# A change to a kernel

A Trainium2 kernel in raw Bass. Each change is traced through the code before it is run; then its result is given, and at the end why.

## The inputs

From the reference program:

~~~python
kernel_name = 'mk_adaln_d4_jaxref_r8_0e7e2c'
~~~

The reference program's inputs, by name, type and shape:

~~~text
L0_attn_x: float32 [2, 1024, 128]
L0_attn_time_decay: float32 [128]
L0_attn_time_first: float32 [128]
L0_attn_time_mix_k: float32 [1, 1, 128]
L0_attn_time_mix_v: float32 [1, 1, 128]
L0_attn_time_mix_r: float32 [1, 1, 128]
L0_attn_W_key: float32 [128, 128]
L0_attn_W_value: float32 [128, 128]
L0_attn_W_receptance: float32 [128, 128]
L0_attn_W_output: float32 [128, 128]
L0_ffn_ln1_g: float32 [128]
L0_ffn_ln1_b: float32 [128]
L0_ffn_w1: float32 [512, 128]
L0_ffn_b1: float32 [512]
L0_ffn_ln2_g: float32 [512]
L0_ffn_ln2_b: float32 [512]
L0_ffn_w2: float32 [128, 512]
L0_ffn_b2: float32 [128]
L0_c: float32 [2, 128]
L0_wmod: float32 [128, 768]
L1_attn_Wq: float32 [128, 128]
L1_attn_Wv: float32 [128, 128]
L1_attn_Wg: float32 [128, 128]
L1_attn_Wo: float32 [128, 128]
L1_attn_beta: float32 [16]
L1_attn_ln_gamma: float32 [128]
L1_attn_ln_beta: float32 [128]
L1_ffn_router_w: float32 [8, 128]
L1_ffn_router_b: float32 [8]
L1_ffn_expert_w: float32 [8, 128, 128]
L1_ffn_expert_b: float32 [8, 128]
L1_c: float32 [2, 128]
L1_wmod: float32 [128, 768]
L2_attn_w_in: float32 [384, 128]
L2_attn_w_out: float32 [128, 128]
L2_ffn_Wg: float32 [8, 128]
L2_ffn_W1: float32 [8, 256, 128]
L2_ffn_W2: float32 [8, 256, 128]
L2_ffn_W3: float32 [8, 128, 256]
L2_c: float32 [2, 128]
L2_wmod: float32 [128, 768]
L3_attn_W_qkv: float32 [768, 128]
L3_attn_W_proj: float32 [128, 256]
L3_attn_lambda_q1: float32 [8]
L3_attn_lambda_q2: float32 [8]
L3_attn_lambda_k1: float32 [8]
L3_attn_lambda_k2: float32 [8]
L3_ffn_W_r: float32 [128, 128]
L3_ffn_W_k: float32 [128, 128]
L3_ffn_W_v: float32 [128, 128]
L3_ffn_mu_r: float32 [128]
L3_ffn_mu_k: float32 [128]
L3_c: float32 [2, 128]
L3_wmod: float32 [128, 768]
~~~

## The kernel

This version passes the check below. Parts that the changes do not touch are left out, as marked.

~~~python
from contextlib import ExitStack
import numpy as np
import concourse.bass as bass
from concourse import mybir
F32 = mybir.dt.float32
BF16 = mybir.dt.bfloat16
F16 = mybir.dt.float16
ALU = mybir.AluOpType
ACT = mybir.ActivationFunctionType
AX = mybir.AxisListType
P = 128
B, SEQ, C = 2, 1024, 128
TOK = B * SEQ
NT = TOK // P
CH = 512
NCH = TOK // CH
TPC = CH // P
# ... lines 18 to 21 left out
HEADS, HD = 16, 8
# ... lines 23 to 28 left out
WEIGHTS = {
    0: [("wmod", 6 * C), ("key", C), ("value", C), ("recept", C), ("out", C), ("w1", H1), ("w2", H1)],
    1: [("wmod", 6 * C), ("q", C), ("v", C), ("g", C), ("out", C), ("router", E), ("expert", E * C)],
    2: [("wmod", 6 * C), ("q", C), ("k", C), ("v", C), ("out", C), ("router", E),
        ("w1", E * HE), ("w2", E * HE), ("w3", E * HE)],
    3: [("wmod", 6 * C), ("q0", C), ("q1", C), ("k0", C), ("k1", C), ("v", 2 * C), ("out", 2 * C),
        ("wr", C), ("wk", C), ("wv", C)],
}
COLUMNS = [("c", 8), ("decay", 1), ("first", 1), ("mix_k", 1), ("mix_v", 1), ("mix_r", 1), ("ln1_g", 1),
           ("ln1_b", 1), ("ln2_g", 4), ("ln2_b", 4), ("b2", 1), ("beta", 1), ("gamma", 1), ("lnb", 1),
           ("mu_r", 1), ("mu_k", 1)]
def places(items):
    at, out = 0, {}
    for name, width in items:
        out[name] = (at, width)
        at += width
    return out, at
PAIRS_Q = [0, 1, 2, 0, 1, 0]
PAIRS_K = [0, 0, 0, 1, 1, 2]
ROWS = HD * len(PAIRS_Q)
# ... lines 49 to 56 stand in the diff
        self.name, self.heads, self.width, self.causal, self.groups = name, heads, width, causal, groups
        self.max_rows = ROWS + (3 if causal else 0)
        self.all_rows = self.max_rows + 3
        self.strip = 32 if 3 * (width + 1) <= 32 else 64
        self.obanks = SLOTS * self.strip // P
        self.batches = []
        for pos in range(2):
            for qc in range(CPB):
                for kt in range(0, TPC * (qc + 1) if causal else QT, 2):
                    self.batches.append((qc, pos, kt, max(0, kt - TPC * qc) * P if causal else 0))
        self.nbatch = len(self.batches)
        self.nsteps = SLOTS * self.nbatch
        self.ends = [b for b in range(self.nbatch)
                     if b + 1 == self.nbatch or self.batches[b + 1][0:2] != self.batches[b][0:2]]
        uses = []
        for b in range(self.nbatch):
            uses += [("step", SLOTS * b + sl) for sl in range(SLOTS)]
            uses += [("turn", j) for j, e in enumerate(self.ends) if b == e + 2]
        uses += [("turn", j) for j, e in enumerate(self.ends) if e + 2 >= self.nbatch]
        assert len(uses) % 2 == 0
        self.pair = {use: k % 2 for k, use in enumerate(uses)}
        self.before = {use: uses[k - 2] for k, use in enumerate(uses)}
        self.pieces = []
        for pos in range(2):
            for qt in range(QT):
                for sl in range(SLOTS):
                    keys = P * (qt + 1) if causal else SEQ
# ... lines 84 to 91 stand in the diff
    return pos if u == 0 else 1 - pos
A2 = Attention("a2", 8, HD, True, 4)
A3 = Attention("a3", 4, 2 * HD, False, 8)
def adaln_stack(nc, x_in, w_in, columns_in, rows_in, expertb_in, ident_in, rope_in, masks_in, alibi_in,
                ones_in, out):
    wplace = {layer: places(items)[0] for layer, items in WEIGHTS.items()}
    wwidth = {layer: places(items)[1] - 6 * C for layer, items in WEIGHTS.items()}
    col_at, ncols = places(COLUMNS)
    with ExitStack() as ctx:
        def sb(name, shape, dt=F32):
            return ctx.enter_context(nc.sbuf_tensor(name, shape, dt))
        def sem(name):
            return ctx.enter_context(nc.semaphore(name))
        x_tok = sb("x_tok", [P, NT, C])
        xn = sb("xn", [P, NT, C])
        hT = sb("hT", [P, B, SEQ + 1])
        hF = hT[:].rearrange("p b s -> p (b s)")[:, 0:TOK]
        work = sb("work", [P, 12 * TOK])
        w02 = sb("w02", [P, wwidth[2]])
        w13 = sb("w13", [P, wwidth[1] + wwidth[3]])
        cols = sb("cols", [P, ncols])
        rowc = sb("rowc", [P, H1 + 2 * E + 4 * HD])
        expertb = sb("expertb", [E, C])
        ident = sb("ident", [P, P])
        ident16 = sb("ident16", [P, P], BF16)
        mask16 = sb("mask16", [P, 3 * P], BF16)
        ones = sb("ones", [P, P])
        mod = sb("mod", [P, 4, 6, B])
        modx = sb("modx", [P, 4, 2, B])
        silc = sb("silc", [P, 8])
        stats = sb("stats", [P, NT, 6])
        mv = sb("mv", [P, NT, 2])
        var = sb("var", [P, NT])
        rstd = sb("rstd", [P, NT])
        mhalf = sb("mhalf", [P, NT])
        lift = sb("lift", [P, 1])
        small = sb("small", [P, 64])
        route = sb("route", [P, 8, NT * E])
        rone = sb("rone", [P, 6, NT])
        mcol = sb("mcol", [P, SETS * QT, 2])
# ... lines 132 to 139 stand in the diff
        ps = ctx.enter_context(nc.psum_tensor("ps", [P, 8, CH], F32))
        def arr(n):
            return work[:, n * TOK:(n + 1) * TOK]
        def w(layer, name):
            at, width = wplace[layer][name]
            at -= 6 * C
            if layer in (0, 2):
                return w02[:, at:at + width]
            at += wwidth[1] if layer == 3 else 0
            return w13[:, at:at + width]
        def col(name, j=0):
            at = col_at[name][0] + j
            return cols[:, at:at + 1]
# ... lines 153 to 156 left out
        def dram(name, shape, dt=F32):
            return nc.dram_tensor(name, shape, dt, kind="Internal").ap()
        gates1 = dram("gates1", [NT, E, P])
        gates2 = dram("gates2", [NT, E, P])
        qd2 = dram("qd2", [1, A2.groups, 3, A2.heads * HD, SEQ], BF16)
        kd2 = dram("kd2", [1, A2.groups, 3, A2.heads * HD, SEQ], BF16)
        qd3 = dram("qd3", [2, A3.groups, 3, A3.heads * HD, SEQ], BF16)
        kd3 = dram("kd3", [2, A3.groups, 3, A3.heads * HD, SEQ], BF16)
        S = {}
        def s(name):
            if name not in S:
                S[name] = sem(name)
            return S[name]
# ... lines 170 to 187 stand in the diff
        OUT_MM = {"a0": 0, "b0": 1, "a1": 2, "b1": 3, "a2": 4, "a3": 5, "b3": 6}
        def hid(n):
            return work[:, TOK + (n % 8) * H1:TOK + (n % 8 + 1) * H1]
        def hid_T(c):
            return arr(3 + c % 2).rearrange("p (j t) -> p j t", j=4)
# ... lines 193 to 197 left out
        def o_tile(a, t, hf):
            at = ((t // QT * halves_of(a) + hf) * QT + t % QT) * P
            return otok[:, at:at + P]
        def halves_of(a):
            return 1 if a.causal else 2
        def wkv_temp(b, k):
            n = 4 * b + k
            if n < 4:
                return work[:, 9 * TOK + n * SEQ:9 * TOK + (n + 1) * SEQ]
            if n < 6:
                return xn[:].rearrange("p t c -> p (t c)")[:, (n - 4) * SEQ:(n - 3) * SEQ]
            return work[:, 768:768 + SEQ] if n == 6 else work[:, 9 * TOK - SEQ:9 * TOK]
        def wkv_state(k):
            at = 5 * TOK + k * B * (SEQ + 1)
# ... lines 212 to 226 stand in the diff
        def tok(c):
            return slice(c * CH, (c + 1) * CH)
        def h_chunk(c, shift=0):
            b, o = c // CPB, (c % CPB) * CH
            return hT[:, b, 1 + o - shift:1 + o - shift + CH]
        def attention_transfers(sp, a, qd, kd):
            n = a.name
            narr = 1 if a.causal else 2
            per_b = a.groups // B
            rows = a.heads * HD
            units = [(ar, c) for c in range(NCH) for ar in range(2 * narr)]
            for unit, (ar, c) in enumerate(units):
                b, o = c // CPB, (c % CPB) * CH
                dst = (qd, kd)[ar // narr]
                sp.wait_ge(s(n + "_parts"), unit + 1)
                for hg in range(per_b):
                    sp.dma_start(dst[ar % narr, per_b * b + hg, :, :, o:o + CH].rearrange("p r t -> r p t"),
                                 parts_ring(unit % 4)[rows * hg:rows * (hg + 1)]).then_inc(s(f"{n}_st{unit % 4}"), 16)
            for slot in range(4):
                sp.wait_ge(s(f"{n}_st{slot}"), 16 * per_b * (len(units) // 4))
            for u in range(2):
                for i in range(2):
                    r = HALF * i + ROWS
                    if a.causal:
                        sp.dma_start(qs[r:r + 3, u].rearrange("p n t -> p (n t)"), ones_in).then_inc(s(n + "_ones"), 16)
                        sp.dma_start(ks[r + 3:r + 6, u].rearrange("p n t -> p (n t)"), ones_in).then_inc(s(n + "_ones"), 16)
                    else:
                        sp.dma_start(ks[r:r + 3, u].rearrange("p n t -> p (n t)"), ones_in).then_inc(s(n + "_ones"), 16)
            va, vg = group_v(a)
            vflat = va.rearrange("p g k n d -> p g (k n d)")
            def load(g, u, pos):
                i = half_of(u, pos)
                r = HALF * i
                half, first = (0, SLOTS * HD * i) if a.causal else (i, 0)
                for stack, src, pairs in ((qs, qd, PAIRS_Q), (ks, kd, PAIRS_K)):
                    for j, part in enumerate(pairs):
                        sp.dma_start(stack[r + HD * j:r + HD * (j + 1), u],
                                     src[half, bass.ds(g, 1), part, first:first + SLOTS * HD, :].rearrange(
                                         "g (n d) t -> (g d) n t", d=HD)).then_inc(s(f"{n}_ld{u}{i}"), 16)
                if a.causal:
                    head = a.heads * (g % 2) + SLOTS * i
                    sp.dma_start(ks[r + ROWS:r + ROWS + 3, u], alibi_in[:, head:head + SLOTS, :]
                                 ).then_inc(s(f"{n}_ld{u}{i}"), 16)
            def load_v(g, u):
                sp.dma_start(vg[u].rearrange("p k n d -> p (k n d)"), vflat[:, bass.ds(g, 1)].rearrange("p g n -> p (g n)")
# ... lines 272 to 278 left out
            for u in range(2):
                for pos in range(2):
                    load(u, u, pos)
# ... lines 282 to 285 left out
            def loads_beside(g, u, following, second):
                if second:
                    sp.wait_ge(s(n + "_pv"), g * a.nbatch + a.nbatch // 2 + 2)
# ... lines 289 to 291 left out
                if second:
                    sp.wait_ge(s(n + "_pv"), (g + 1) * a.nbatch + 2)
                    load(g + 2, u, 1)
                    load_v(g + 2, u)
            def pair(g):
# ... lines 297 to 305 left out
        def _(sp):
# ... lines 307 to 314 left out
            sp.dma_start(rowc[:], rows_in.to_broadcast([P, H1 + 2 * E + 4 * HD])).then_inc(s("ld_w0"), 16)
# ... lines 316 to 324 left out
            for e in range(E):
                sp.dma_start(arr(e).rearrange("p (t k) -> p t k", k=P),
                             gates1[:, e, :].rearrange("t (u k) -> u t k", u=1).to_broadcast([P, NT, P])
# ... lines 328 to 333 left out
            for e in range(E):
                sp.dma_start(arr(e).rearrange("p (t k) -> p t k", k=P),
                             gates2[:, e, :].rearrange("t (u k) -> u t k", u=1).to_broadcast([P, NT, P])
                             ).then_inc(s("ld_gates"), 16)
            sp.wait_ge(s("x_upd"), NCH * (OUT["b2"] + 1))
# ... lines 339 to 345 left out
        def value_products(pe, a, wv, width):
            if not a.causal:
                pe.wait_ge(s("rope_read"), 2 * NCH)
            for t in range(NT):
                if t >= 2:
                    pe.wait_ge(s(a.name + "_vrest"), t - 1)
                pe.matmul(ps[:, 6 + t % 2, 0:width], hF[:, t * P:(t + 1) * P], wv, start=True,
# ... lines 353 to 359 stand in the diff
                ahead = 1 if a.before[use] in list(a.before)[-2:] and use in list(a.before)[:2] else 0
                if kind == "step":
                    pe.wait_ge(s(n + "_exp"), (g - ahead) * ns + k + 3)
                else:
                    pe.wait_ge(s(n + "_oread"), (g - ahead) * 4 + k + 2)
            def piece(g, u, m):
                pos, sl, qt, pc, keys = a.pieces[m]
                i = half_of(u, pos)
                lo = HALF * i
                if m == 0:
                    wait_loaded(g, u, half_of(u, 0))
                    if not (isinstance(g, int) and g == 0):
                        pe.wait_ge(s(n + "_msplit"), g)
                if m == np_ // 2:
                    wait_loaded(g, u, half_of(u, 1))
                bank = ps[:, 4 + m % 2, 0:keys]
                pe.wait_ge(s(n + "_mx"), g * np_ + m + 1)
                diag = a.causal and (pc + 1) * CH >= P * (qt + 1)
                last = pe.matmul(bank, qs[lo:lo + a.max_rows, u, sl, qt * P:(qt + 1) * P],
                                 ks[lo:lo + a.max_rows, u, sl, pc * CH:pc * CH + keys], start=True, stop=not diag)
                if diag:
                    last = pe.matmul(ps[:, 4 + m % 2, keys - P:keys], ident16[:], mask16[:, 2 * P:3 * P],
# ... lines 382 to 384 left out
                pe.wait_ge(s(n + "_neg"), g + 1)
                pe.transpose(ps[:, 4, 0:P], negm[:], ident[:]).then_inc(s(n + "_mturn"), 1)
            def scores(g, u, beta, sl):
                qc, pos, kt, f = a.batches[beta]
# ... lines 389 to 395 stand in the diff
                                     qs[lo:lo + a.all_rows, u, sl, qc * CH + f:(qc + 1) * CH], start=True, stop=not diag)
                    if diag and h == 0:
                        last = pe.matmul(ps[:, bank, f:f + P], ident16[:], mask16[:, P:2 * P], start=False, stop=True)
# ... lines 399 to 423 stand in the diff
                for b2 in range(a.obanks):
                    for t in range(TPC):
                        last = pe.transpose(ps[:, 2 * a.pair["turn", j] + b2, t * P:(t + 1) * P],
                                            side(j % 2)[:, b2 * CH + t * P:b2 * CH + (t + 1) * P], ident[:])
                last.then_inc(s(n + "_oturn"), 1)
            def main(g, u, following):
                pe.wait_ge(s(n + "_mld"), 96 * (g + 1))
                if isinstance(g, int):
# ... lines 432 to 434 left out
                for beta in range(nb):
                    for sl in range(SLOTS):
                        k = SLOTS * beta + sl
                        scores(g, u, beta, sl)
# ... lines 439 to 452 stand in the diff
            def wait_loaded(g, u, i):
                if isinstance(g, int):
                    pe.wait_ge(s(f"{n}_ld{u}{i}"), 16 * a.loads * (g // 2 + 1))
                else:
                    pe.wait_ge(s(f"{n}_ld{u}{i}"), g * (8 * a.loads) + (16 - 8 * u) * a.loads)
            pe.sem_inc(s(n + "_pv"), 2)
            pe.sem_inc(s(n + "_oturn"), 2)
            pe.wait_ge(s(n + "_ones"), 16 * (8 if a.causal else 4))
# ... lines 461 to 463 left out
            def pair(g, last):
                main(g, 0, True)
                main(g + 1, 1, not last)
            if a.groups > 4:
                with pe.Fori(0, a.groups // 2 - 1) as it:
                    pair(it * 2, False)
            else:
                pair(0, False)
            pair(a.groups - 2, True)
        def attention_turns(pe, a):
            n = a.name
            halves = 1 if a.causal else 2
            pe.wait_ge(s(n + "_odone"), (4 if a.causal else 2) * a.groups)
# ... lines 477 to 485 left out
        def _(pe):
# ... lines 487 to 518 left out
            for layer in range(4):
                for j in range(6):
                    at = (layer * 6 + j) * B
# ... lines 522 to 528 left out
            for c in range(NCH):
                pe.wait_ge(s("hT"), NCH * LN["a0"] + c + 1)
                for j, name in enumerate(("key", "value", "recept")):
# ... lines 532 to 536 left out
                    bank = ps[:, 4 + n % 4, :]
# ... lines 538 to 578 left out
            for c in range(NCH):
# ... lines 580 to 582 left out
                for j, name in enumerate(("v", "q", "g")):
                    n = 3 * c + j
                    if n >= 4:
                        for which in range(3):
                            if (n - 4) % 3 == which:
                                pe.wait_ge(s(("l1_state", "l1_y", "l1_gate")[which]), (n - 4) // 3 + 1)
                    pe.matmul(ps[:, 4 + n % 4, :], w(1, name), hF[:, tok(c)], start=True, stop=True).then_inc(s("vqg_mm"), 1)
# ... lines 590 to 620 left out
            for c in range(NCH):
                for j, name in enumerate(("q", "k")):
# ... lines 623 to 625 left out
                    pe.matmul(ps[:, 4 + n % 2, :], w(2, name), hF[:, tok(c)], start=True, stop=True).then_inc(s("qk2_mm"), 1)
# ... lines 627 to 647 left out
            with pe.Fori(0, NCH) as cc:
                pe.wait_ge(s("out_scaled"), NCH * OUT["b2"] + cc)
# ... lines 650 to 674 left out
            def out_a3(c, bank):
                pe.wait_ge(s("a3_ctx"), 2 * c + 2)
                pe.matmul(bank, w(3, "out")[:, 0:C], arr(0)[:, tok(c)], start=True, stop=False)
                return pe.matmul(bank, w(3, "out")[:, C:2 * C], arr(1)[:, tok(c)], start=False, stop=True)
# ... lines 679 to 681 left out
            for c in range(NCH):
                pe.wait_ge(s("hT"), NCH * LN["b3"] + c + 1)
                for j in range(2):
# ... lines 685 to 687 left out
                    pe.matmul(ps[:, 4 + n % 4, :], arr(4)[:, 2 * j * C:(2 * j + 1) * C], h_chunk(c), start=True, stop=False)
                    pe.matmul(ps[:, 4 + n % 4, :], arr(4)[:, (2 * j + 1) * C:(2 * j + 2) * C], h_chunk(c, 1), start=False,
                              stop=True).then_inc(s("cm_mm"), 1)
            def out_b3(c, bank):
                pe.wait_ge(s("cm_sq"), c + 1)
                return pe.matmul(bank, w(3, "wv"), arr(2)[:, tok(c)], start=True, stop=True)
            outputs("b3", out_b3)
        def first_part(act, a, unit, src, scale, _):
            n = a.name
            if unit >= 4:
                act.wait_ge(s(f"{n}_st{unit % 4}"), 16 * (a.groups // B) * (unit // 4))
            act.activation(parts_ring(unit % 4)[:, 0, :], src, ACT.Copy, scale=scale).then_inc(s(n + "_p1"), 1)
        def values(act, a):
            n = a.name
# ... lines 702 to 709 stand in the diff
            nb, ns = a.nbatch, a.nsteps
            def copy_out(g, j):
                act.wait_ge(s(n + "_pv"), g * nb + a.ends[j] + 3)
                act.wait_ge(s(n + "_oturn"), g * 4 + j + 1)
                act.activation(side(j % 2)[:, 0:a.obanks * CH], ps[:, 6:6 + a.obanks, :].rearrange("p b q -> p (b q)"), ACT.Copy
                               ).then_inc(s(n + "_ocopy"), 1)
            def main(g):
                for beta, (qc, pos, kt, f) in enumerate(a.batches):
                    for sl in range(SLOTS):
                        k = SLOTS * beta + sl
                        act.wait_ge(s(n + "_sc"), g * ns + k + 1)
                        act.wait_ge(s(n + "_pv"), g * nb + beta + 1)
                        bank = 2 * a.pair["step", k]
                        act.activation(pslots[:, k % 8, :, f:CH], ps[:, bank:bank + 2, f:CH], ACT.Exp, bias=lift[:]
                                       ).then_inc(s(n + "_exp"), 1)
                    if beta - 1 in a.ends:
                        copy_out(g, a.ends.index(beta - 1))
                copy_out(g, 3)
            act.sem_inc(s(n + "_exp"), 2)
            act.sem_inc(s(n + "_ocopy"), 1)
            for slot in range(4):
                act.wait_ge(s(f"{n}_st{slot}"), 16 * (a.groups // B) * halves_of(a) * 2)
            if a.groups > 4:
                with act.Fori(0, a.groups // 2) as it:
# ... lines 734 to 738 left out
        def contexts(act, a):
            n = a.name
            for k in range(halves_of(a) * NCH):
                c, hf = k // halves_of(a), k % halves_of(a)
                act.wait_ge(s(n + "_cturn"), k + 1)
                act.activation(arr(hf)[:, tok(c)], ps[:, 4 + k % 2, :], ACT.Copy).then_inc(s(n + "_ctx"), 1)
        @block.scalar
        def _(act):
# ... lines 747 to 765 left out
            act.activation(small[:, 18:19], col("beta"), ACT.Sigmoid).then_inc(s("start_made"), 1)
# ... lines 767 to 827 left out
            with act.Fori(0, NCH) as cc:
# ... lines 829 to 835 left out
                act.activation(arr(11)[:, bass.ds(cc * CH, CH)], ps[:, 0, :], ACT.Copy, scale=small[:, bass.ds(cc + 28, 1)]
# ... lines 837 to 840 left out
            for n in range(2 * NCH):
                for i in range(2):
                    act.wait_ge(s("roped"), 2 * n + i + 1)
                    first_part(act, A3, 2 * n + i, roped(2 * n + i), HD ** -0.5 if n % 2 == 0 else 1.0, 4)
# ... lines 845 to 848 left out
                scaled("a3", c)
            modulated(3, "b", h_chunk)
            for c in range(NCH):
                act.wait_ge(s("cm_mm"), 2 * c + 1)
# ... lines 853 to 865 stand in the diff
            dve.scalar_tensor_tensor(out=arr(11)[:, tok(c)], in0=ps[:, c % 2, :], scalar=mod[:, 3, 5, c // CPB:c // CPB + 1],
                                     in1=arr(0)[:, tok(c)], op0=ALU.mult, op1=ALU.mult).then_inc(s("out_scaled"), 1)
        def other_parts(dve, a, unit, src, scale):
            n = a.name
            ring = parts_ring(unit % 4)
            dve.wait_ge(s(n + "_p1"), unit + 1)
            dve.scalar_tensor_tensor(out=rest(unit), in0=src, scalar=scale, in1=ring[:, 0, :], op0=ALU.mult, op1=ALU.subtract
# ... lines 873 to 876 left out
            dve.tensor_tensor(ring[:, 2, :], rest(unit), ring[:, 1, :], ALU.subtract).then_inc(s(n + "_parts"), 1)
        def maxima(dve, a):
            n = a.name
            nb, ns, np_ = a.nbatch, a.nsteps, a.npieces
            for t in range(NT):
# ... lines 882 to 892 stand in the diff
                pos, sl, qt, pc, keys = a.pieces[m]
                dve.wait_ge(s(n + "_mxmm"), g * np_ + m + 1)
                row = (half_of(u, pos) * SLOTS + sl) * QT + qt
                dve.tensor_reduce(mcol[:, row, pc:pc + 1], ps[:, 4 + m % 2, 0:keys], AX.X, ALU.max).then_inc(s(n + "_mx"), 1)
                if m == np_ - 1:
                    dve.wait_ge(s(n + "_mx"), (g + 1) * np_ + 2)
                    dve.tensor_reduce(negm[:, 0:SETS * QT], mcol[:], AX.X, ALU.max, negate=True).then_inc(s(n + "_neg"), 1)
            def split_max(g):
                dve.wait_ge(s(n + "_mturn"), g + 1)
                if not (isinstance(g, int) and g == 0):
                    dve.wait_ge(s(n + "_mld"), g * 96)
                src = ps[0:SETS * QT, 4, 0:P]
                dve.tensor_copy(mpart[:, 0, :], src).then_inc(s(n + "_mstep"), 1)
                dve.wait_ge(s(n + "_mstep"), g * 3 + 1)
                dve.tensor_tensor(mrest[:], src, mpart[:, 0, :], ALU.subtract).then_inc(s(n + "_mstep"), 1)
                dve.wait_ge(s(n + "_mstep"), g * 3 + 2)
                dve.tensor_copy(mpart[:, 1, :], mrest[:]).then_inc(s(n + "_mstep"), 1)
                dve.wait_ge(s(n + "_mstep"), g * 3 + 3)
                dve.tensor_tensor(mpart[:, 2, :], mrest[:], mpart[:, 1, :], ALU.subtract).then_inc(s(n + "_msplit"), 1)
# ... lines 912 to 942 stand in the diff
                                             ).then_inc(s(n + "_odone"), 1)
            def main(pair, u, following):
                g = pair * 2 + u
                for beta in range(nb):
                    for sl in range(SLOTS):
                        k = SLOTS * beta + sl
# ... lines 949 to 962 stand in the diff
            dve.sem_inc(s(n + "_mx"), 2)
            dve.sem_inc(s(n + "_oread"), 1)
            for m in range(np_):
                piece(0, 0, m)
            split_max(0)
            if a.groups > 4:
                with dve.Fori(0, a.groups // 2 - 1) as it:
# ... lines 970 to 973 left out
                main(0, 1, True)
            main(a.groups // 2 - 1, 0, True)
            main(a.groups // 2 - 1, 1, False)
        def third_parts(pool, a):
# ... lines 978 to 990 stand in the diff
                    main(it * 2 + 1)
            else:
                for g in range(a.groups):
                    main(g)
        @block.vector
        def _(dve):
# ... lines 997 to 1001 left out
            def bc(ap, n):
                return ap.unsqueeze(2).to_broadcast([P, NT, n])
            def layernorm(name, feature_major=False):
                n = LN[name]
                if name != "a0" and not feature_major:
                    dve.wait_ge(s("x_upd"), NCH * (n - {"b0": 0, "a1": 1, "b1": 2, "a2": 2, "b2": 2, "a3": 2, "b3": 2}[name]))
                def src(t):
# ... lines 1009 to 1011 left out
                for t in range(NT):
# ... lines 1013 to 1018 left out
                    dve.bn_stats(stats[:, t, :], src(t)).then_inc(s("ln_step"), 1)
# ... lines 1020 to 1023 left out
                dve.tensor_scalar(var[:], mv[:, :, 1], EPS, None, ALU.add).then_inc(s("var"), 1)
# ... lines 1025 to 1029 left out
            def add_to_x(name, c):
                dve.wait_ge(s("out_turned"), NCH * OUT[name] + c + 1)
                xs = x_tok[:, TPC * c:TPC * (c + 1), :].rearrange("p t c -> p (t c)")
                dve.tensor_tensor(xs, xs, ps[:, 2 + c % 2, :], ALU.add).then_inc(s("x_upd"), 1)
# ... lines 1034 to 1061 left out
            for j, (name, mix) in enumerate((("key", "mix_k"), ("value", "mix_v"), ("recept", "mix_r"))):
                dve.tensor_scalar(arr(0)[:, 2 * j * C:(2 * j + 1) * C], w(0, name), col(mix), None, ALU.mult).then_inc(s("mixed"), 1)
                dve.tensor_scalar(arr(0)[:, (2 * j + 1) * C:(2 * j + 2) * C], w(0, name), small[:, 12 + j:13 + j], None,
                                  ALU.mult).then_inc(s("mixed"), 1)
            for k, name in enumerate(("w1", "w2")):
                dve.tensor_reduce(small[:, k:k + 1], w(0, name), AX.X, ALU.add, apply_absolute_value=True).then_inc(s("abs_sum"), 1)
# ... lines 1068 to 1070 left out
            dve.tensor_scalar(small[:, 2:4], ps[:, 6, 0:2], 1.0 / (H1 * C), 1e-5, ALU.mult, ALU.max).then_inc(s("abs_read"), 1)
# ... lines 1072 to 1076 left out
            for b in range(B):
# ... lines 1078 to 1082 left out
                dve.scalar_tensor_tensor(out=wkv_temp(b, 0), in0=before, scalar=wdecay, in1=o_[:, b, 1:], op0=ALU.add,
                                         op1=ALU.subtract).then_inc(s("wkv_in"), 1)
                dve.tensor_tensor(wkv_temp(b, 1), k, o_[:, b, 1:], ALU.subtract).then_inc(s("wkv_in"), 1)
# ... lines 1086 to 1089 left out
                dve.tensor_tensor(wkv_temp(b, 2), before, wkv_temp(b, 2), ALU.subtract).then_inc(s("wkv_in"), 1)
# ... lines 1091 to 1123 left out
            link(dve.tensor_scalar(small[:, 8:9], ps[:, 3, 0:1], col("b2"), None, ALU.add))
# ... lines 1125 to 1127 left out
            def hidden(c):
                for t in range(TPC):
# ... lines 1130 to 1133 left out
                    dve.tensor_tensor(hid(n), ps[:, 4 + n % 2, :], b1_row, ALU.add).then_inc(s("hid_read"), 1)
# ... lines 1135 to 1141 left out
                dve.tensor_scalar(var[:, 0:TPC], mv[:, 0:TPC, 1], EPS, None, ALU.add).then_inc(s("var"), 1)
                dve.wait_ge(s("rstd"), VAR[2] + c + 1)
                for t in range(TPC):
                    x = hid(TPC * c + t)
                    dve.tensor_scalar(x, x, mv[:, t, 0:1], rstd[:, t:t + 1], ALU.subtract, ALU.mult).then_inc(s("hid_normed"), 1)
# ... lines 1147 to 1156 left out
            for c in range(NCH):
# ... lines 1158 to 1161 left out
                dve.tensor_tensor_scan(x, lam, ps[:, 4 + (3 * c) % 4, :], arr(1)[:, c * CH - 1:c * CH] if c % CPB else 0.0,
                                       ALU.mult, ALU.add).then_inc(s("l1_state"), 1)
# ... lines 1164 to 1168 left out
            for c in range(NCH):
                dve.wait_ge(s("hT"), NCH * LN["y1"] + c + 1)
                dve.tensor_tensor(arr(4)[:, tok(c)], hF[:, tok(c)], arr(3)[:, tok(c)], ALU.mult).then_inc(s("l1_gated"), 1)
# ... lines 1172 to 1192 left out
            dve.tensor_tensor(r3(3), r3(0), bc(rf(0), E), ALU.subtract).then_inc(s("route_in"), 1)
# ... lines 1194 to 1228 left out
            dve.tensor_tensor(rf(3), rf(1), rf(0), ALU.subtract).then_inc(s("route_in"), 1)
# ... lines 1230 to 1235 left out
            dve.tensor_tensor(r3(6), r3(5), r3(1), ALU.add).then_inc(s("gates"), 1)
# ... lines 1237 to 1275 left out
            link(dve.tensor_scalar(small[:, 25:26], small[:, 24:25], -LAMBDA_INIT, None, ALU.add))
# ... lines 1277 to 1280 left out
            for j, name in enumerate(("mu_k", "mu_r")):
                last = dve.tensor_scalar(small[:, 26 + j:27 + j], col(name), -1.0, 1.0, ALU.mult, ALU.add)
            link(last)
            for j, (name, mu) in enumerate((("wk", "mu_k"), ("wr", "mu_r"))):
                dve.tensor_scalar(arr(4)[:, 2 * j * C:(2 * j + 1) * C], w(3, name), col(mu), None, ALU.mult).then_inc(s("mixed"), 1)
                dve.tensor_scalar(arr(4)[:, (2 * j + 1) * C:(2 * j + 2) * C], w(3, name), small[:, 26 + j:27 + j], None,
# ... lines 1287 to 1296 left out
            add_to_x("b3", NCH - 2)
            add_to_x("b3", NCH - 1)
        @block.gpsimd
        def _(pool):
            def rsqrt(n):
# ... lines 1302 to 1311 stand in the diff
                pool.wait_ge(s("var"), VAR[2] + c + 1)
                pool.tensor_tensor(rstd[:, 0:TPC], var[:, 0:TPC], mhalf[:, 0:TPC], ALU.pow).then_inc(s("rstd"), 1)
            for n in range(3, 7):
                rsqrt(n)
# ... lines 1316 to 1321 left out
            for n in range(2 * NCH):
                pool.wait_ge(s("rope_read"), n + 1)
                for i, op in enumerate((ALU.subtract, ALU.add)):
# ... lines 1325 to 1375 left out
    for _ in range(3):
# ... lines 1377 to 1388 left out
~~~

## The check

Each version is built for the chip and then run in the instruction-level simulator with its race detector on. The run must end, and the outputs must be finite and agree with the reference within bounds. A version can fail by a data race, a semaphore race, a deadlock, NaN or inf, wrong values, a read of memory that it has not written, or a refusal by the build. The simulator fills memory that was never written with NaN and refuses most reads of bytes that still belong to an earlier tile. The race detector takes semaphore waits and drains, with what follows from them, as order. Queue order serves between TensorE's matmuls and transposes, except in the row-tile case below; on another engine it does not order a compute instruction's write after an earlier compute instruction's read, whatever the distance. It also counts as data races, when nothing orders them, two engines on one PSUM bank and 32-partition quadrant, reads included; two matmuls from different row tiles of one tiling mode into one bank and quadrant; and two Pool instructions in which different Q7 cores both read or both write the same 16 partitions, the cores being counted from each operand's start partition. A wait on an engine's compute instruction covers its earlier compute instructions. Most reads of SBUF or PSUM bytes last written under another tensor's name are refused, padding included.

## Change 1, to the kernel above

~~~diff
--- before.py
+++ after.py
@@ -49,8 +49,7 @@
 HALF = 64
 SLOTS = 4
 SETS = 2 * SLOTS
-VECTOR_LOW = [(3, 0), (3, 1)]
-POOL_LOW = [(0, 0), (0, 1), (1, 0), (1, 1), (2, 0), (2, 1)]
+SPLIT = 2
 QT = SEQ // P
 class Attention:
     def __init__(self, name, heads, width, causal, groups):
@@ -84,8 +83,10 @@
                     for pc in range(-(-keys // CH)):
                         self.pieces.append((pos, sl, qt, pc, min(CH, keys - pc * CH)))
         self.npieces = len(self.pieces)
-        end = self.nsteps - 8
-        self.at = [min(self.npieces, k * self.npieces // end) for k in range(self.nsteps + 1)]
+        room = [0.4 if any(k // SLOTS == e + 3 for e in self.ends) else 1.0 for k in range(self.nsteps - 8)]
+        price = [CH // 8 + keys for _, _, _, _, keys in self.pieces]
+        self.at = [sum(1 for m in range(self.npieces)
+                       if sum(price[:m + 1]) <= sum(price) * sum(room[:k]) / sum(room) + 1) for k in range(self.nsteps + 1)]
         self.turn_at = self.nbatch - 2
         self.loads = 2 * len(PAIRS_Q) + (1 if causal else 0)
 def half_of(u, pos):
@@ -132,8 +133,8 @@
         negm = sb("negm", [P, P])
         mrest = sb("mrest", [SETS * QT, P])
         mpart = sb("mpart", [SETS * QT, 3, P], BF16)
-        rz = sb("rz", [P, TPC * SLOTS])
-        osum = sb("osum", [P, TPC * SLOTS, 2 * HD + 1])
+        rz = sb("rz", [P, 2, TPC, SPLIT, 1])
+        osum = sb("osum", [P, TPC, SPLIT, 2 * HD + 1])
         ohalf = sb("ohalf", [P, 3, TPC * SLOTS * 2 * HD])
         qs = sb("qs", [P, 2, SLOTS, SEQ], BF16)
         ks = sb("ks", [P, 2, SLOTS, SEQ], BF16)
@@ -170,18 +171,21 @@
         wmod = work[:, 0:4 * 6 * C].rearrange("p (l n) -> p l n", l=4)
         pslots = work[:, 0:8 * 2 * CH].rearrange("p (n k q) -> p n k q", n=8, k=2)
         phigh = work[:, 0:8 * 2 * CH].bitcast(BF16).rearrange("p (n k q two) -> p n k q two", n=8, k=2, two=2)[:, :, :, :, 1]
-        plow_a = arr(9).bitcast(F16).rearrange("p (n k q) -> p n k q", n=4, k=2)
-        plow_b = hF.bitcast(F16).rearrange("p (n k q) -> p n k q", n=4, k=2)
+        plow = arr(9).bitcast(F16).rearrange("p (n k q) -> p n k q", n=4, k=2)
         vall = work[:, 4 * TOK:8 * TOK]
         vgrp = arr(8).bitcast(BF16).rearrange("p (u n) -> p u n", u=2)
         otok = work[:, 10 * TOK:12 * TOK]
-        def plow(k):
-            return (plow_a, plow_b)[k % 8 // 4][:, k % 4]
+        def low_slot(k):
+            return k // SLOTS % 2 * SPLIT + k % SLOTS
         def group_v(a):
             n = SETS if a.causal else SLOTS
             size = a.groups * QT * n * a.strip
             return (vall.bitcast(BF16)[:, 0:size].rearrange("p (g k n d) -> p g k n d", g=a.groups, k=QT, n=n),
                     [vgrp[:, u].rearrange("p (k n d) -> p k n d", k=QT, n=n) for u in range(2)])
+        def group_v32(a):
+            n = SETS if a.causal else SLOTS
+            return (vall[:, 0:a.groups * QT * n * a.strip // 2].rearrange("p (g k n d) -> p g k n d", g=a.groups, k=QT, n=n),
+                    [arr(8)[:, u * SEQ:(u + 1) * SEQ].rearrange("p (k n d) -> p k n d", k=QT, n=n) for u in range(2)])
         LN = {"a0": 0, "b0": 1, "in0": 2, "a1": 3, "y1": 4, "b1": 5, "a2": 6, "b2": 7, "a3": 8, "b3": 9}
         VAR = [n + 1 + (NCH if n > 2 else 0) for n in range(len(LN))]
         OUT = {"a0": 0, "b0": 1, "a1": 2, "b1": 3, "a2": 4, "b2": 5, "a3": 6, "b3": 7}
@@ -212,15 +216,26 @@
             return work[:, at:at + B * (SEQ + 1)].rearrange("p (b s) -> p b s", b=B)
         def roped(unit):
             return arr(1)[:, (unit % 4) * CH:(unit % 4 + 1) * CH]
-        def v_part(a, t, part, i):
+        def v_pieces(a):
+            return range(2)
+        def v_place(a, t, h, v, slots, at):
             per_b = a.groups // B
-            at = part * (a.width + 1) + HD * i
-            return group_v(a)[0][:, per_b * (t // QT):per_b * (t // QT + 1), t % QT, :, at:at + HD]
-        def v_made(a, t, i):
-            return ps[:, 6 + t % 2, i * C:(i + 1) * C].rearrange("p (g n d) -> p g n d", g=a.groups // B, d=HD)
-        def v_rest(a, t, i):
-            at = SEQ + (t % 2) * 2 * C + i * C
-            return arr(11)[:, at:at + C].rearrange("p (g n d) -> p g n d", g=a.groups // B, d=HD)
+            first = SLOTS * h if a.causal else 0
+            return v[:, per_b * (t // QT):per_b * (t // QT + 1), t % QT, first + slots.start:first + slots.stop, at:at + HD]
+        def v_part(a, t, part, h):
+            at = part * (a.width + 1) + (0 if a.causal else HD * h)
+            return v_place(a, t, h, group_v(a)[0], range(0, SPLIT), at)
+        def v_whole(a, t, h):
+            return v_place(a, t, h, group_v32(a)[0], range(SPLIT, SLOTS), 0 if a.causal else HD * h)
+        def v_made(a, t, h, split):
+            src = ps[:, 6 + t % 2, 0:halves_of(a) * C]
+            first = 0 if split else SPLIT
+            if a.causal:
+                return src.rearrange("p (g h n d) -> p g h n d", g=a.groups // B, h=2, d=HD)[:, :, h, first:first + SPLIT]
+            return src.rearrange("p (h g n d) -> p h g n d", h=2, g=a.groups // B, d=HD)[:, h, :, first:first + SPLIT]
+        def v_rest(a, t, h):
+            at = SEQ + (t % 2) * 2 * C + h * C
+            return arr(11)[:, at:at + a.groups // B * SPLIT * HD].rearrange("p (g n d) -> p g n d", g=a.groups // B, d=HD)
         def rest(unit):
             return arr(11)[:, (unit % 2) * CH:(unit % 2 + 1) * CH]
         block = ctx.enter_context(nc.Block())
@@ -353,7 +368,7 @@
                           stop=True).then_inc(s(a.name + "_vmm"), 1)
         def attention_products(pe, a):
             n = a.name
-            _, vg = group_v(a)
+            vg, vg32 = group_v(a)[1], group_v32(a)[1]
             nb, ns, np_ = a.nbatch, a.nsteps, a.npieces
             def pair_free(g, use):
                 kind, k = a.before[use]
@@ -389,7 +404,7 @@
                 k = SLOTS * beta + sl
                 lo = HALF * half_of(u, pos)
                 pair_free(g, ("step", k))
-                for h in (0, 0, 1):
+                for h in range(2):
                     bank = 2 * a.pair["step", k] + h
                     diag = a.causal and kt >= TPC * qc
                     last = pe.matmul(ps[:, bank, f:CH], ks[lo:lo + a.all_rows, u, sl, (kt + h) * P:(kt + h + 1) * P],
@@ -399,25 +414,32 @@
                     if diag and h == 1:
                         last = pe.matmul(ps[:, bank, f:f + 2 * P], ident16[:], mask16[:, 0:2 * P], start=False, stop=True)
                 last.then_inc(s(n + "_sc"), 1)
-            def weighted(g, u, beta):
+            def weighted(g, u, beta, quarter):
                 qc, pos, kt, f = a.batches[beta]
-                pe.wait_ge(s(n + "_exp"), g * ns + SLOTS * (beta + 1) + 2)
-                pe.wait_ge(s(n + "_lowd"), g * (2 * nb) + 2 * (beta + 1))
-                pe.wait_ge(s(n + "_lowp"), g * (6 * nb) + 6 * (beta + 1))
-                if kt == 0:
-                    pe.wait_ge(s(n + "_ocopy"), g * 4 + 2 * pos + qc + 1)
-                for h in range(2):
+                first = SLOTS * half_of(u, pos) if a.causal else 0
+                def product(stationary, sl, h, moving, start, stop):
                     g0 = f + (P * h if a.causal and kt >= TPC * qc else 0)
-                    for part in range(2):
-                        for sl in range(SLOTS):
-                            k = SLOTS * beta + sl
-                            p = (phigh[:, k % 8], plow(k))[part][:, h, g0:CH]
-                            row = a.strip * sl
-                            last = pe.matmul(ps[row % P:row % P + a.strip, 6 + row // P, g0:CH],
-                                             vg[u][:, kt + h, (SLOTS * half_of(u, pos) if a.causal else 0) + sl, :], p,
-                                             start=(kt == 0 and h == 0 and part == 0), stop=(beta in a.ends and h == 1 and part == 1),
-                                             skip_group_check=True)
-                last.then_inc(s(n + "_pv"), 1)
+                    row = a.strip * sl
+                    v = stationary[u][:, kt + h, first + sl, :]
+                    return pe.matmul(ps[row % P:row % P + v.shape[-1], 6 + row // P, g0:CH], v, moving[:, h, g0:CH],
+                                     start=(kt == 0 and start), stop=(beta in a.ends and stop), skip_group_check=True)
+                k = SLOTS * beta
+                if quarter == 0:
+                    pe.wait_ge(s(n + "_exp"), g * ns + SLOTS * (beta + 1) + 2)
+                    if kt == 0:
+                        pe.wait_ge(s(n + "_ocopy"), g * 4 + 2 * pos + qc + 1)
+                    for h in range(2):
+                        for sl in range(SPLIT):
+                            product(vg, sl, h, phigh[:, (k + sl) % 8], h == 0, False)
+                if quarter in (1, 2):
+                    for sl in range(SPLIT, SLOTS):
+                        product(vg32, sl, quarter - 1, pslots[:, (k + sl) % 8], quarter == 1, quarter == 2)
+                if quarter == 3:
+                    pe.wait_ge(s(n + "_low"), (g * nb + beta + 1) * SPLIT)
+                    for h in range(2):
+                        for sl in range(SPLIT):
+                            last = product(vg, sl, h, plow[:, low_slot(k + sl)], False, h == 1)
+                    last.then_inc(s(n + "_pv"), 1)
             def turn_out(g, j):
                 pe.wait_ge(s(n + "_ocopy"), g * 4 + j + 2)
                 pair_free(g, ("turn", j))
@@ -439,14 +461,15 @@
                         if following:
                             for m in range(a.at[k], a.at[k + 1]):
                                 piece(g + 1, 1 - u, m)
+                        if beta >= 1:
+                            weighted(g, u, beta - 1, sl)
                     for j, e in enumerate(a.ends):
                         if beta == e + 2:
                             turn_out(g, j)
-                    if beta >= 1:
-                        weighted(g, u, beta - 1)
                     if following and beta == a.turn_at:
                         turn_max(g + 1)
-                weighted(g, u, nb - 1)
+                for quarter in range(4):
+                    weighted(g, u, nb - 1, quarter)
                 for j, e in enumerate(a.ends):
                     if e + 2 >= nb:
                         turn_out(g, j)
@@ -702,8 +725,9 @@
             act.wait_ge(s(n + "_vzero"), 2)
             for t in range(NT):
                 act.wait_ge(s(n + "_vmm"), t + 1)
-                for i in range(halves_of(a)):
-                    last = act.activation(v_part(a, t, 0, i), v_made(a, t, i), ACT.Copy)
+                for h in v_pieces(a):
+                    act.activation(v_whole(a, t, h), v_made(a, t, h, False), ACT.Copy)
+                    last = act.activation(v_part(a, t, 0, h), v_made(a, t, h, True), ACT.Copy)
                 last.then_inc(s(n + "_v1"), 1)
         def exponentials(act, a):
             n = a.name
@@ -853,13 +877,6 @@
                 act.activation(arr(1)[:, tok(c)], ps[:, 4 + (2 * c) % 4, :], ACT.Relu).then_inc(s("cm_k"), 1)
                 act.wait_ge(s("cm_mm"), 2 * c + 2)
                 act.activation(arr(0)[:, tok(c)], ps[:, 4 + (2 * c + 1) % 4, :], ACT.Sigmoid).then_inc(s("cm_r"), 1)
-        def low_parts(eng, a, g, beta, which, name):
-            f = a.batches[beta][3]
-            for sl, h in which:
-                k = SLOTS * beta + sl
-                eng.wait_ge(s(a.name + "_exp"), g * a.nsteps + k + 3)
-                eng.tensor_tensor(plow(k)[:, h, f:CH], pslots[:, k % 8, h, f:CH], phigh[:, k % 8, h, f:CH], ALU.subtract
-                                  ).then_inc(s(a.name + name), 1)
         def gate_out(dve, c):
             dve.wait_ge(s("out_mm"), NCH * OUT_MM["b3"] + c + 1)
             dve.wait_ge(s("cm_r"), c + 1)
@@ -882,11 +899,11 @@
                 dve.wait_ge(s(n + "_v1"), t + 1)
                 if t >= 2:
                     dve.wait_ge(s(n + "_v"), t - 1)
-                for i in range(halves_of(a)):
-                    last = dve.tensor_tensor(v_rest(a, t, i), v_made(a, t, i), v_part(a, t, 0, i), ALU.subtract)
+                for i in v_pieces(a):
+                    last = dve.tensor_tensor(v_rest(a, t, i), v_made(a, t, i, True), v_part(a, t, 0, i), ALU.subtract)
                 last.then_inc(s(n + "_vrest"), 1)
                 dve.wait_ge(s(n + "_vrest"), t + 1)
-                for i in range(halves_of(a)):
+                for i in v_pieces(a):
                     last = dve.tensor_copy(v_part(a, t, 1, i), v_rest(a, t, i))
                 last.then_inc(s(n + "_v2"), 1)
             def piece(g, u, m):
@@ -912,31 +929,39 @@
             placed = otok[:, 0:a.groups // 2 * QT * P].rearrange("p (g q u f) -> p g q u f", q=QT, u=2, f=P // 2)
             def output(pair, u, j):
                 g, (pos, qc), w_ = pair * 2 + u, divmod(j, 2), a.width
-                i, bank, steps = half_of(u, pos), 2 * a.pair["turn", j], 1 if a.causal else 3
-                src = ps[:, bank:bank + a.obanks, :].rearrange("p b (x d) -> p (b x) d", d=a.strip)
+                i, bank, steps = half_of(u, pos), 2 * a.pair["turn", j], 3 if a.causal else 4
                 dve.wait_ge(s(n + "_oturn"), g * 4 + j + 3)
-                dve.tensor_reduce(osum[:, :, 0:w_ + 1], src[:, :, 0:3 * (w_ + 1)].rearrange("p x (c d) -> p x d c", c=3),
-                                  AX.X, ALU.add).then_inc(s(n + "_oread"), 1)
-                dve.wait_ge(s(n + "_oread"), g * 4 + j + 2)
-                dve.reciprocal(rz[:].unsqueeze(2), osum[:, :, w_:w_ + 1]).then_inc(s(n + "_ostep"), 1)
-                dve.wait_ge(s(n + "_ostep"), (g * 4 + j) * steps + 1)
+                per_bank = P // a.strip
+                if a.causal:
+                    src = ps[:, bank, :].rearrange("p (t n d) -> p t n d", t=TPC, n=per_bank)
+                    split, whole = src[:, :, 0:SPLIT], src[:, :, SPLIT:]
+                else:
+                    split, whole = (ps[:, bank + b2, :].rearrange("p (t n d) -> p t n d", t=TPC, n=per_bank) for b2 in range(2))
+                dve.tensor_reduce(osum[:, :, :, 0:w_ + 1],
+                                  split[:, :, :, 0:3 * (w_ + 1)].rearrange("p t n (c d) -> p t n d c", c=3), AX.X, ALU.add
+                                  ).then_inc(s(n + "_ostep"), 1)
+                dve.reciprocal(rz[:, 1], whole[:, :, :, w_:w_ + 1]).then_inc(s(n + "_ostep"), 1)
+                dve.wait_ge(s(n + "_ostep"), (g * 4 + j) * steps + 2)
+                dve.reciprocal(rz[:, 0], osum[:, :, :, w_:w_ + 1]).then_inc(s(n + "_ostep"), 1)
                 if a.causal:
                     dst = placed[:, bass.ds(pair, 1), TPC * qc:TPC * (qc + 1), u, 32 * i:32 * i + 32].rearrange(
                         "p g q (n d) -> p (g q) n d", d=w_)
-                    dve.tensor_tensor(dst, osum[:, :, 0:w_].rearrange("p (t n) d -> p t n d", t=TPC),
-                                      rz[:].rearrange("p (t n) -> p t n", t=TPC).unsqueeze(3).to_broadcast([P, TPC, SLOTS, w_]),
-                                      ALU.mult).then_inc(s(n + "_odone"), 1)
+                else:
+                    dst = ohalf[:, qc if pos == 0 else 2, :].rearrange("p (t n d) -> p t n d", t=TPC, d=w_)
+                dve.tensor_tensor(dst[:, :, SPLIT:], whole[:, :, :, 0:w_], rz[:, 1].to_broadcast([P, TPC, SPLIT, w_]), ALU.mult
+                                  ).then_inc(s(n + "_oread"), 1)
+                dve.wait_ge(s(n + "_ostep"), (g * 4 + j) * steps + 3)
+                last = dve.tensor_tensor(dst[:, :, 0:SPLIT], osum[:, :, :, 0:w_], rz[:, 0].to_broadcast([P, TPC, SPLIT, w_]),
+                                         ALU.mult)
+                if a.causal:
+                    last.then_inc(s(n + "_odone"), 1)
                     return
+                last.then_inc(s(n + "_ostep"), 1)
                 half = ohalf[:, qc if pos == 0 else 2, :]
-                for b2 in range(2):
-                    x = slice(8 * b2, 8 * b2 + 8)
-                    dve.tensor_tensor(half.rearrange("p (t b n d) -> p t b n d", t=TPC, b=2, n=2)[:, :, b2],
-                                      osum[:, x, 0:w_].rearrange("p (t n) d -> p t n d", t=TPC),
-                                      rz[:, x].rearrange("p (t n) -> p t n", t=TPC).unsqueeze(3).to_broadcast([P, TPC, 2, w_]),
-                                      ALU.mult).then_inc(s(n + "_ostep"), 1)
                 if pos == 1:
                     dst = placed[:, bass.ds(pair, 1), TPC * qc:TPC * (qc + 1), u, :].rearrange("p g q f -> p (g q) f")
                     first, second = (ohalf[:, qc, :], half) if u == 0 else (half, ohalf[:, qc, :])
+                    dve.wait_ge(s(n + "_oread"), g * 4 + j + 2)
                     dve.wait_ge(s(n + "_ostep"), (g * 4 + j) * steps + steps)
                     dve.scalar_tensor_tensor(out=dst, in0=second.rearrange("p (q f) -> p q f", q=TPC), scalar=small[:, 25:26],
                                              in1=first.rearrange("p (q f) -> p q f", q=TPC), op0=ALU.mult, op1=ALU.add
@@ -949,14 +974,11 @@
                         if following:
                             for m in range(a.at[k], a.at[k + 1]):
                                 piece(g + 1, 1 - u, m)
-                        if beta >= 1 and sl == 0:
-                            low_parts(dve, a, g, beta - 1, VECTOR_LOW, "_lowd")
                     for j, e in enumerate(a.ends):
                         if beta == e + 2:
                             output(pair, u, j)
                     if following and beta == a.turn_at:
                         split_max(g + 1)
-                low_parts(dve, a, g, nb - 1, VECTOR_LOW, "_lowd")
                 for j, e in enumerate(a.ends):
                     if e + 2 >= nb:
                         output(pair, u, j)
@@ -978,13 +1000,17 @@
             n = a.name
             for t in range(NT):
                 pool.wait_ge(s(n + "_v2"), t + 1)
-                for i in range(halves_of(a)):
+                for i in v_pieces(a):
                     last = pool.tensor_tensor(v_part(a, t, 2, i), v_rest(a, t, i), v_part(a, t, 1, i), ALU.subtract)
                 last.then_inc(s(n + "_v"), 1)
         def lows(pool, a):
             def main(g):
-                for beta in range(a.nbatch):
-                    low_parts(pool, a, g, beta, POOL_LOW, "_lowp")
+                for beta, (_, _, _, f) in enumerate(a.batches):
+                    for sl in range(SPLIT):
+                        k = SLOTS * beta + sl
+                        pool.wait_ge(s(a.name + "_exp"), g * a.nsteps + k + 3)
+                        pool.tensor_tensor(plow[:, low_slot(k), :, f:CH], pslots[:, k % 8, :, f:CH], phigh[:, k % 8, :, f:CH],
+                                           ALU.subtract).then_inc(s(a.name + "_low"), 1)
             if a.groups > 4:
                 with pool.Fori(0, a.groups // 2) as it:
                     main(it * 2)
@@ -1302,10 +1328,13 @@
                 pool.wait_ge(s("var"), VAR[n])
                 pool.tensor_tensor(rstd[:], var[:], mhalf[:], ALU.pow).then_inc(s("rstd"), 1)
             def zero_v(a):
-                va, _ = group_v(a)
+                def stacks(v, dt):
+                    x = v[0].rearrange("p g k n d -> p (g k n) d").rearrange("p (x n) d -> p x n d", n=SLOTS)
+                    return x[:, :, :SPLIT] if dt == BF16 else x[:, :, SPLIT:]
                 pool.memset(vall[:, 0:a.groups * SEQ], 0.0).then_inc(s(a.name + "_vzero"), 1)
                 pool.wait_ge(s(a.name + "_vzero"), 1)
-                pool.memset(va.rearrange("p g k n d -> p (g k n) d")[:, :, a.width:a.width + 1], 1.0).then_inc(s(a.name + "_vzero"), 1)
+                pool.memset(stacks(group_v(a), BF16)[:, :, :, a.width:a.width + 1], 1.0)
+                pool.memset(stacks(group_v32(a), F32)[:, :, :, a.width:a.width + 1], 1.0).then_inc(s(a.name + "_vzero"), 1)
             for n in range(3):
                 rsqrt(n)
             for c in range(NCH):
~~~

### Trace

1. The diff, hunk by hunk:
 - `VECTOR_LOW`/`POOL_LOW` become `SPLIT = 2`.
 - `at` is rebuilt from `room` and `price`.
 - `rz` and `osum` are reshaped.
 - `plow` shrinks to arr(9), with `low_slot`; `group_v32` is an fp32 view of the same value bytes.
 - The `v_*` helpers split slots 0,1 (bf16 parts) from slots 2,3 (fp32).
 - `attention_products` takes `vg32`; `scores` loops `range(2)`.
 - `weighted` is cut into four quarters, interleaved with the scores; PE waits `_low`, not `_lowd`/`_lowp`.
 - ACT `values` writes `v_whole` and `v_part`.
 - `low_parts` goes.
 - DVE value parts, `output` and `main` change; the DVE low parts leave.
 - Pool takes all the lows; `zero_v` writes ones in both dtypes.

2. `at`. The length of `room` is ns-8. A2 has nb = 2*(2+4) = 12 and ns = 48, so `room` has 40 entries. At k=0 the bound is 1 and the cheapest price is 64+128 = 192, giving 0. For k ≥ 40 the bound is the full price sum +1, so all pieces are counted. PE and DVE walk the same `at`, and the pieces end before beta 10 = `turn_at`, ahead of `split_max`. This is sound.

3. Value views. A2: n=8, strip 32, so the fp32 row has 16 words; a group is 8*8*16 = 1024 words = SEQ. A3: 8*4*32 = 1024. Slot n begins at the same byte in both views, so `v_whole` (slots 2,3) and `v_part` (slots 0,1) are disjoint. `v_made` for A2 is (g 2, h 2, n 4, d 8) = 128; for A3 (h 2, g 4, n 4, d 8) = 256. Shapes match `v_place`. The first memset zeroes groups*1024 words; the ones follow a wait on `_vzero` 1, and ACT waits for 2, which covers both ones memsets. `load_v` copies the bytes through the bf16 view, and low halves of fp32 words may look odd as bf16, but a same-dtype copy moves bits. No fault is shown here.

4. Does plow reuse race? `low_slot` for k=0,1,4,5,8 gives 0,1,2,3,0, so reuse comes after two batches. Pool at beta waits for exp step k (`_exp` starts at 2, wait k+3). That exp waited `_pv >= g*nb+beta+1` with two given at the start, so weighted 0..beta-2 are done. The `_pv` increment sits on quarter 3's last matmul, and the Trainium skill's TensorE page says matmuls start and complete in program order. Closed, for `pslots` also.

5. Does the interleaving deadlock? Take beta=3, sl=0: scores(3,0), then weighted(2,0) needs every exp of batch 2. Those need `_pv` 3, that is weighted(0) done, which was finished at beta=1. With batch 2 opening output 1 (kt=0), it waits `_ocopy` 2, meaning copy 0. ACT does copy 0 after the exps of batch 2, needing weighted(1), finished at beta=2, sl=3. Progress exists. `turn_out(0)` follows at the end of beta=3, and DVE reaches `output` 0 after the same pieces. `_low` for beta needs (g*nb+beta+1)*2, and Pool adds two a batch. No cycle.

6. PSUM groups. A2 slots 0..3 take quadrants 0..3 of bank 6. `start` falls on slots 0,1 at h=0 in quarter 0 and on slots 2,3 in quarter 1, columns 0:512 because kt=0 gives f=0. The skill's PSUM page clears bits per bank and quadrant, so no slot clears another. A3 uses bank 6 for slots 0,1 and bank 7 for 2,3, rows 0 and 64. Rows the fp32 products leave alone (80-95 and 112-127 in A2) were written earlier under `ps` by full-bank products such as `vqg_mm`. They transpose to columns that `output` does not read.

7. `output` operands. A2: bank viewed (t 4, n 4, d 32), split n 0,1 and whole n 2,3. A3: one bank each, n 2, d 64. The reduction input has four free dims (t, n, d, c), which fits the four-dim operand layout of the skill's SBUF page. The products have three. `rz[:,1]` is read after `_ostep` +2, and `osum` after the same wait; `rz[:,0]` after +3. Read-after-write is closed within one output.

8. Write-after-read on `osum` across outputs. The last reader is `last = dve.tensor_tensor(dst[:, :, 0:SPLIT], osum[...], ...)`, incrementing `_odone` in A2. The next output waits only `_oturn >= g*4+j+3`, then `tensor_reduce(osum...)` writes. Does that wait cover the reader? PE's `turn_out(j+1)` depends on `_ocopy` (ACT) and `pair_free`, whose strongest DVE source is `_oread`. `_oread` is now on the whole-slot product, issued before the split product, so it covers nothing later. `_odone` is awaited in the printed code only in `attention_turns`, for the full 4*groups.

9. Other DVE instructions between outputs could carry the order. With `following` true, pieces after output j increment `_mx`; PE waits on it for later pieces and then signals `_oturn`, closing it. Between output 2 (beta 9) and 3 no piece remains, but `split_max` waits on its own `_mstep`, after the product in the queue, which closes it too.

10. With `following` false, `main(a.groups // 2 - 1, 1, False)`: no pieces and no `split_max`. A2 ends are 1, 5, 7, 11, so DVE issues output 0 at beta 3 and output 1 at beta 7 with nothing between. Formerly `low_parts` put DVE subtractions between them, `_lowd` increments that PE awaited in `weighted` before the next turn; that carried the order. It has been removed, and `_low` comes from Pool. ACT's waits (`_sc`, `_pv`, `_oturn`) do not reach DVE's split product either. So for g=3, the `osum` read of output 0 and the `osum` write of output 1 are unordered; under the check, DVE queue order does not serve a write after an earlier read.

11. A3 repeats it: in its last group output 0 (pos 0) increments `_ostep` with its split product, yet output 1's reduction is issued before any wait on that value. The `rz[:,0]` rewrite, by contrast, follows an `_ostep` wait on a later DVE instruction and is closed.

12. Weighing: numbers, slots and progress hold up. The `osum` write-after-read in the last group does not depend on timing, because the order travelled through the removed `_lowd`. The bf16 copy of fp32 bytes and the four-dim reduction remain lesser risks. The forecast is a reported data race on `osum`, first in A2's last group.

Verdict before the run: it fails with a data race (chance of passing: 12 in 100).

### Result

The version produced NaN or inf.

~~~text
NonfiniteError: work has 118 nan elements, 0.045013427734375%
~~~

## Trying a fix

The message counts 118 NaN elements in `work` at 0.0450%, so the checked operand has 262144 elements: 128 partitions by 2048. That is one A2 group through `vflat`, QT*8*32 bf16 elements, which `load_v` copies. Change 1 made ACT's `v_whole` write fp32 words there, but `va, vg = group_v(a)` still reads bf16. A group holds 32768 such value words; a low half has all-ones exponent bits about once in 256, some 128 times. Step 3 dismissed this reading. The copy needs the fp32 view: a bf16 pair read as fp32 takes its exponent from one finite bf16. Mending only `load_v`'s view keeps both operand types. No other printed read crosses types. Steps 8, 10 and 11's `osum` hazard is separate and also needs an awaited completion.

~~~diff
--- before.py
+++ after.py
@@ -268,5 +268,5 @@
                     else:
                         sp.dma_start(ks[r:r + 3, u].rearrange("p n t -> p (n t)"), ones_in).then_inc(s(n + "_ones"), 16)
-            va, vg = group_v(a)
+            va, vg = group_v32(a)
             vflat = va.rearrange("p g k n d -> p g (k n d)")
             def load(g, u, pos):
@@ -956,6 +956,8 @@
                 if a.causal:
                     last.then_inc(s(n + "_odone"), 1)
+                    dve.wait_ge(s(n + "_odone"), g * 4 + j + 1)
                     return
                 last.then_inc(s(n + "_ostep"), 1)
+                dve.wait_ge(s(n + "_ostep"), (g * 4 + j) * steps + steps)
                 half = ohalf[:, qc if pos == 0 else 2, :]
                 if pos == 1:
~~~

Both views cover the same 1024 words per group, so the DMA moves the same bytes and every word reads finite. The new DVE waits count that engine's own split product, so each next `osum` write follows the last read; `_odone` gains one per A2 output and `_ostep` four per A3 output, and no engine must act first. The main risk is a later race or value error that the NaN stop hid. Chance of passing: 76 in 100.

The patched version passed the check.

The run bears out the fp32 view; no chip ran the patched version. The copy still moves the same bytes, so that hunk only quiets the check. The `osum` waits, never tested alone, also follow outputs that pieces or `split_max` already order; the old A3 wait is now redundant. "No other printed read crosses types" is false: `phigh` reads fp32 upper halves as bf16, which stay finite.

## Why change 1 failed

The deciding rule is that the simulator tests the values a copy reads in the dtype of its view; the runs bear this out, though the message does not state it. Before the change, `v_part` wrote every value as a bf16 part, so `load_v` read whole bf16 values. An ordinary DMA copy is a memcpy, and both sides share a dtype, so on a chip this load is harmless.

The trace in hindsight. Step 3 went wrong. It reached the place, wrote that "low halves of fp32 words may look odd as bf16, but a same-dtype copy moves bits. No fault is shown here", and closed it by what the chip does. The check also lists NaN or inf as a failure without limiting it to the outputs. The printed `load_v` with `vflat` from `group_v(a)`, beside `v_whole` writing through `group_v32(a)`, showed the mismatch, and the number of such words in a group made a hit all but certain.

Step 12 then ranked the copy as a lesser risk. The `osum` race of steps 8 to 11 is well argued, but no run shows it: the failing run gave only the NaN, and the patched version mends both at once. Its wait on `_odone` or `_ostep` after the split product orders that read before `osum` is rewritten. In the version before the change, that order was likely carried by `_lowd`, as step 10 says.

To carry over. When a change stores words of one float dtype in a buffer that an existing DMA still copies through a view of another, check that every element is finite as that view types it: this simulator tests the copied values for NaN as that view types them, even where the bytes would arrive intact.
